# A change to a kernel

A Trainium2 kernel in raw Bass. Each change is traced through the code before it is run; then its result is given, and at the end why.

## The inputs

From the reference program:

~~~python
kernel_name = 'mk_dlrm_tower_d1_rec_r8_f0e18f'
~~~

The reference program's inputs, by name, type and shape:

~~~text
dense_ctx: float32 [512, 16]
ids: int32 [512, 50]
tbl_0: float32 [1250, 16]
tbl_1: float32 [125000, 16]
tbl_2: float32 [125000, 16]
tbl_3: float32 [125000, 16]
tbl_4: float32 [12500, 16]
tbl_5: float32 [125000, 16]
tbl_6: float32 [1000, 16]
tbl_7: float32 [1250, 16]
tbl_8: float32 [125000, 16]
tbl_9: float32 [1000, 16]
tbl_10: float32 [1000, 16]
tbl_11: float32 [125000, 16]
tbl_12: float32 [1250, 16]
tbl_13: float32 [1250, 16]
tbl_14: float32 [1250, 16]
tbl_15: float32 [125000, 16]
tbl_16: float32 [1000, 16]
tbl_17: float32 [1000, 16]
tbl_18: float32 [12500, 16]
tbl_19: float32 [125000, 16]
tbl_20: float32 [125000, 16]
tbl_21: float32 [1250, 16]
tbl_22: float32 [1250, 16]
tbl_23: float32 [12500, 16]
tbl_24: float32 [1250, 16]
tbl_25: float32 [12500, 16]
tbl_26: float32 [1000, 16]
tbl_27: float32 [1000, 16]
tbl_28: float32 [1000, 16]
tbl_29: float32 [1250, 16]
tbl_30: float32 [1250, 16]
tbl_31: float32 [125000, 16]
tbl_32: float32 [1250, 16]
tbl_33: float32 [1250, 16]
tbl_34: float32 [12500, 16]
tbl_35: float32 [12500, 16]
tbl_36: float32 [125000, 16]
tbl_37: float32 [125000, 16]
tbl_38: float32 [1250, 16]
tbl_39: float32 [1000, 16]
tbl_40: float32 [125000, 16]
tbl_41: float32 [12500, 16]
tbl_42: float32 [1000, 16]
tbl_43: float32 [12500, 16]
tbl_44: float32 [1000, 16]
tbl_45: float32 [125000, 16]
tbl_46: float32 [12500, 16]
tbl_47: float32 [1250, 16]
tbl_48: float32 [1250, 16]
tbl_49: float32 [12500, 16]
W_top1: float32 [1241, 512]
b_top1: float32 [512]
W_top2: float32 [512, 256]
b_top2: float32 [256]
W_top3: float32 [256, 1]
~~~

## The kernel

This version passes the check below.

~~~python
import itertools
from contextlib import ExitStack
import numpy as np
import concourse.bass as bass
from concourse import mybir
P = 128
B = 512
TILES = B // P
F = 50
D = 16
W = 2 * D
ROWS = [1250, 125000, 125000, 125000, 12500, 125000, 1000, 1250, 125000, 1000, 1000, 125000, 1250,
        1250, 1250, 125000, 1000, 1000, 12500, 125000, 125000, 1250, 1250, 12500, 1250, 12500, 1000,
        1000, 1000, 1250, 1250, 125000, 1250, 1250, 12500, 12500, 125000, 125000, 1250, 1000, 125000,
        12500, 1000, 12500, 1000, 125000, 12500, 1250, 1250, 12500]
R = 10
SMALL = [f for f in range(F) if ROWS[f] <= R * P]
LARGE = [f for f in range(F) if ROWS[f] > R * P]
SLOTS = SMALL + LARGE
NS = len(SMALL)
NL = len(LARGE)
H1 = 512
H2 = 256
Q = 4
QP = P // Q
SIDE = 64
HJ = QP // 2
J = HJ // 2
CH = 12
GC = CH + 1
XS = 1
YS = XS + CH
MS = YS + CH
HALF = NL // 2
UPPER = NS - 1
MID = UPPER + NS
LATE = MID + CH
COLS = LATE + CH - 1
WIDE = SIDE - 1
XB = COLS - WIDE
TAIL = 4
CUT = YS - TAIL
BC = 4
SC = 3
NBC = -(-NS // BC)
NSC = -(-NS // SC)
ROUND = 1.5 * 2 ** 23
TABLE_PARTS = [(0, SC), (SC, 3 * SC), (3 * SC, 6 * SC), (6 * SC, NS)]
def field_groups(size):
    return [(a, min(a + size, NS)) for a in range(0, NS, size)]
def build_tower(nc, ids, ids_t, extra, small, w1, w2, b2, w3, ident_in, iota_in, out, *tables):
    f32 = mybir.dt.float32
    bf16 = mybir.dt.bfloat16
    i32 = mybir.dt.int32
    ALU = mybir.AluOpType
    ACT = mybir.ActivationFunctionType
    AX = mybir.AxisListType
    ctx = ExitStack()
    with ctx:
        def sb(name, shape, dt=f32):
            return ctx.enter_context(nc.sbuf_tensor(name, shape, dt))
        def ps(name, shape):
            return ctx.enter_context(nc.psum_tensor(name, shape, f32))
        def sem(name):
            return ctx.enter_context(nc.semaphore(name))
        ids_sb = sb("ids_sb", [P, TILES, F], i32)
        ids_t_sb = sb("ids_t_sb", [NS, B], i32)
        ident = sb("ident", [P, P])
        iota = sb("iota", [P, 3 + R])
        table = sb("table", [P, NS, R * D])
        w1_sb = sb("w1_sb", [P, CH, H1])
        w2_sb = sb("w2_sb", [P, H1 // P, H2])
        b2_sb = sb("b2_sb", [1, H2])
        w3_sb = sb("w3_sb", [P, H2])
        ident_bf = sb("ident_bf", [P, P], bf16)
        quot_f = sb("quot_f", [NS, B])
        quot_t = sb("quot_t", [P, B], bf16)
        quot = sb("quot", [P, TILES, NS])
        rem = sb("rem", [P, TILES, NS])
        mask = sb("mask", [P, TILES, NS, R])
        onehot = sb("onehot", [P, 2, NS, P])
        square = sb("square", [P, BC * P])
        picked = sb("picked", [P, 3, SC, D, R])
        fixed = sb("fixed", [P, 2, 2 * NS - 1, W])
        moving = sb("moving", [P, TILES, MS, W])
        scols = sb("scols", [P, 2, QP, COLS])
        mcols = sb("mcols", [P, 2, QP, MS])
        blocks = sb("blocks", [P, 2, QP, MS, Q])
        z = sb("z", [P, TILES, CH, P])
        ones = sb("ones", [1, P])
        h1t = sb("h1t", [P, H1 // P, P])
        h2w = sb("h2w", [P, H2])
        y = sb("y", [P, TILES])
        gram = ps("gram", [P, Q, 512])
        p1 = ps("p1", [P, H1])
        pt = ps("pt", [P, BC * P])
        psm = ps("psm", [P, 2, 512])
        ids_loaded = sem("ids_loaded")
        ids_t_loaded = sem("ids_t_loaded")
        consts_loaded = sem("consts_loaded")
        tables_loaded = [sem(f"tables_loaded{n}") for n in range(len(TABLE_PARTS))]
        w1_loaded = sem("w1_loaded")
        w2_loaded = sem("w2_loaded")
        extra_loaded = sem("extra_loaded")
        cleared = sem("cleared")
        tail_gathered = sem("tail_gathered")
        mid_gathered = [sem(f"mid_gathered{t}") for t in range(TILES)]
        late_gathered = [sem(f"late_gathered{t}") for t in range(TILES)]
        selector_ready = sem("selector_ready")
        quot_ready = sem("quot_ready")
        ones_ready = sem("ones_ready")
        bcast_made = sem("bcast_made")
        bcast_used = sem("bcast_used")
        onehot_ready = sem("onehot_ready")
        rows_made = sem("rows_made")
        rows_used = sem("rows_used")
        folded = sem("folded")
        padded = sem("padded")
        smalls_placed = sem("smalls_placed")
        small_cols = sem("small_cols")
        mid_cols = sem("mid_cols")
        late_cols = sem("late_cols")
        mid_upper = sem("mid_upper")
        late_upper = sem("late_upper")
        zeroed = sem("zeroed")
        mid_blocks = [sem(f"mid_blocks{n}") for n in range(2)]
        late_blocks = [sem(f"late_blocks{n}") for n in range(2)]
        y_made = sem("y_made")
        x_made = sem("x_made")
        y_copied = [sem(f"y_copied{n}") for n in range(2)]
        x_copied = [sem(f"x_copied{n}") for n in range(2)]
        pair_copied = [sem(f"pair_copied{n}") for n in range(2)]
        sums_made = sem("sums_made")
        h1t_ready = sem("h1t_ready")
        tail_sums = [sem(f"tail_sums{k}") for k in range(H1 // P)]
        tail_ready = [sem(f"tail_ready{k}") for k in range(H1 // P)]
        p2_made = sem("p2_made")
        y_ready = sem("y_ready")
        stored = sem("stored")
        dve_step = sem("dve_step")
        block = ctx.enter_context(nc.Block())
        top_mask = iota[:, 2 + R:3 + R]
        def gram_out(bank, cols, j, a, b):
            g = gram[SIDE * (j // HJ):SIDE * (j // HJ) + cols, bank + j % HJ // J, 0:QP * GC]
            return g.rearrange("p (c q j) -> p c q j", c=GC, q=Q)[:, a:b, :, j % J]
        def diagonal(copy, t, q, a, b):
            return copy(blocks[QP * q:QP * (q + 1), t % 2, :, a:b, q], mcols[QP * q:QP * (q + 1), t % 2, :, a:b])
        def unload(copy, t, half, h, bank, a, b, chunk):
            g = gram[SIDE * half:SIDE * half + WIDE, bank:bank + 2, 0:QP * GC].rearrange("p n (c j) -> p c n j", c=GC)
            to = z[SIDE * h:SIDE * h + WIDE, t, chunk:chunk + (b - a) // 2, SIDE * half:SIDE * (half + 1)]
            return copy(to.rearrange("p k (n j) -> p k n j", n=2),
                        g[:, 1 + a:1 + b].rearrange("p (k h) n j -> p k h n j", h=2)[:, :, h])
        def unload_pair(copy, t, half):
            return copy(z[SIDE:SIDE + 1, t, 0, SIDE * half:SIDE * (half + 1)].rearrange("p (n j) -> p n j", n=2),
                        gram[SIDE * half:SIDE * half + 1, 0:2, 0:QP])
        def hidden_sums(t, k):
            if t < TILES - 1:
                return p1[:, P * k:P * (k + 1)]
            return (psm[:, 0, 0:P], psm[:, 1, 0:P], p1[:, 0:P], gram[:, 2, 0:P])[k]
        @block.sync
        def _(sp):
            sp.dma_start(ids_sb[:], ids).then_inc(ids_loaded, 16)
            sp.dma_start(ids_t_sb[:], ids_t).then_inc(ids_t_loaded, 16)
            sp.dma_start(iota[:], iota_in).then_inc(consts_loaded, 16)
            sp.dma_start(ident[:], ident_in).then_inc(consts_loaded, 16)
            for n, (a, b) in enumerate(TABLE_PARTS):
                sp.dma_start(table[:, a:b, :], small.rearrange("p (s c) -> p s c", s=NS)[:, a:b, :]
                             ).then_inc(tables_loaded[n], 16)
            sp.dma_start(w1_sb[:], w1.rearrange("p (c n) -> p c n", c=CH)).then_inc(w1_loaded, 16)
            for side in range(2):
                sp.dma_start(z[SIDE * side + WIDE:SIDE * (side + 1)], extra[side:side + 1]).then_inc(extra_loaded, 16)
            sp.dma_start(w2_sb[:], w2.rearrange("(k p) n -> p k n", p=P)).then_inc(w2_loaded, 16)
            sp.dma_start(b2_sb[:], b2).then_inc(w2_loaded, 16)
            sp.dma_start(w3_sb[:], w3.to_broadcast([P, H2])).then_inc(w2_loaded, 16)
            sp.wait_ge(y_ready, TILES)
            sp.dma_start(out.rearrange("(p t) o -> p (t o)", t=TILES), y[:]).then_inc(stored, 16)
            sp.wait_ge(stored, 16)
        @block.gpsimd
        def _(pool):
            pool.wait_ge(ids_loaded, 16)
            for t in range(TILES):
                for n in range(HALF):
                    nc.gpsimd.indirect_dma_start(
                        moving[:, t, YS + n, 0:D], None, tables[n],
                        bass.IndirectOffsetOnAxis(ap=ids_sb[:, t, NS + n:NS + n + 1], axis=0),
                    ).then_inc(mid_gathered[t], 16)
                for n in range(HALF):
                    nc.gpsimd.indirect_dma_start(
                        moving[:, t, XS + n, 0:D], None, tables[HALF + n],
                        bass.IndirectOffsetOnAxis(ap=ids_sb[:, t, NS + HALF + n:NS + HALF + n + 1], axis=0),
                    ).then_inc(tail_gathered if t == TILES - 1 and XS + n >= CUT else late_gathered[t], 16)
        @block.scalar
        def _(act):
            act.wait_ge(consts_loaded, 32)
            nc.scalar.copy(ident_bf[:], ident[:]).then_inc(selector_ready, 1)
            def onehots(t):
                for u, (a, b) in enumerate(field_groups(BC)):
                    n = NBC * t + u
                    act.wait_ge(bcast_made, n + 1)
                    if n >= 1:
                        act.wait_ge(onehot_ready, n)
                    nc.scalar.activation(square[:, 0:(b - a) * P], pt[:, 0:(b - a) * P], ACT.Square,
                                         bias=iota[:, 1 + R:2 + R]).then_inc(bcast_used, 1)
                    if t >= 2 and u == 0:
                        act.wait_ge(rows_made, NSC * (t - 1))
                    act.wait_ge(bcast_used, n + 1)
                    nc.scalar.activation(onehot[:, t % 2, a:b, :],
                                         square[:, 0:(b - a) * P].rearrange("p (f b) -> p f b", b=P),
                                         ACT.Relu, bias=1.0, scale=-1.0).then_inc(onehot_ready, 1)
                    yield
            def place_smalls(t):
                act.wait_ge(folded, NSC * (t + 1))
                act.wait_ge(padded, 1)
                nc.scalar.copy(moving[:, t, YS:, D:], fixed[:, t % 2, UPPER:UPPER + CH, 0:D]).then_inc(smalls_placed, 1)
                nc.scalar.copy(moving[:, t, 0:YS, D:], fixed[:, t % 2, UPPER + CH + 1:, 0:D]).then_inc(smalls_placed, 1)
                if t >= 2:
                    act.wait_ge(small_cols, t - 1)
                nc.scalar.copy(fixed[:, t % 2, 0:UPPER, D:], fixed[:, t % 2, UPPER + 1:, 0:D]).then_inc(smalls_placed, 1)
            def raise_mid(t):
                act.wait_ge(mid_cols, t + 1)
                if t >= 2:
                    act.wait_ge(y_made, 2 * (t - 1))
                    act.wait_ge(x_made, 2 * (t - 1))
                act.wait_ge(zeroed, 1)
                for q in range(2):
                    diagonal(nc.scalar.copy, t, q, YS, MS).then_inc(mid_blocks[0], 1)
                nc.scalar.activation(scols[:, t % 2, :, MID:LATE], mcols[:, t % 2, :, YS:], ACT.Copy,
                                     scale=top_mask).then_inc(mid_upper, 1)
            def raise_late(t, a, b):
                n = t + (2 if a else 1)
                act.wait_ge(late_cols, n)
                for q in range(2):
                    diagonal(nc.scalar.copy, t, q, a, b).then_inc(late_blocks[0], 1)
                first, last = max(a, XS), min(b, YS - 1)
                if a:
                    act.wait_ge(x_made, 2 * n - 2)
                nc.scalar.activation(scols[:, t % 2, :, LATE + first - XS:LATE + last - XS],
                                     mcols[:, t % 2, :, first:last], ACT.Copy, scale=top_mask).then_inc(late_upper, 1)
            def unload_y(t):
                act.wait_ge(y_made, 2 * (t + 1))
                for h in range(2):
                    unload(nc.scalar.copy, t, 0, h, 2, 0, CH, 0).then_inc(y_copied[0], 1)
            def unload_x(t, a, b):
                act.wait_ge(x_made, 2 * (t + (2 if a else 1)))
                for h in range(2):
                    unload(nc.scalar.copy, t, 0, h, 0, a, b, (CH + a) // 2).then_inc(x_copied[0], 1)
                if not a:
                    act.wait_ge(y_copied[0], 2 * (t + 1))
                    unload_pair(nc.scalar.copy, t, 0).then_inc(pair_copied[0], 1)
            def hidden(t):
                act.wait_ge(sums_made, t + 1)
                if t >= 1:
                    act.wait_ge(p2_made, t)
                nc.scalar.activation(h1t[:], p1[:].rearrange("p (k b) -> p k b", b=P), ACT.Relu).then_inc(h1t_ready, 1)
            def hidden_part(k):
                act.wait_ge(tail_sums[k], 1)
                if k == 0:
                    act.wait_ge(p2_made, TILES - 1)
                nc.scalar.activation(h1t[:, k, :], hidden_sums(TILES - 1, k), ACT.Relu).then_inc(tail_ready[k], 1)
            units = itertools.chain.from_iterable(onehots(t) for t in range(TILES))
            def selectors(count):
                for _ in range(count):
                    next(units)
            selectors(NBC + 2)
            place_smalls(0)
            selectors(3)
            raise_mid(0)
            selectors(2)
            unload_y(0)
            selectors(1)
            raise_late(0, 0, YS)
            place_smalls(1)
            selectors(1)
            unload_x(0, 0, CH)
            selectors(4)
            raise_mid(1)
            selectors(1)
            unload_y(1)
            hidden(0)
            selectors(3)
            place_smalls(2)
            raise_late(1, 0, YS)
            selectors(1)
            unload_x(1, 0, CH)
            selectors(3)
            raise_mid(2)
            hidden(1)
            unload_y(2)
            place_smalls(3)
            raise_late(2, 0, YS)
            unload_x(2, 0, CH)
            hidden(2)
            raise_mid(3)
            unload_y(3)
            raise_late(3, 0, CUT)
            unload_x(3, 0, CH - TAIL)
            raise_late(3, CUT, YS)
            unload_x(3, CH - TAIL, CH)
            hidden_part(0)
            hidden_part(2)
        @block.vector
        def _(dve):
            steps = [0]
            def step(ins):
                steps[0] += 1
                ins.then_inc(dve_step, 1)
                dve.wait_ge(dve_step, steps[0])
            nc.vector.memset(ones[:], 1.0).then_inc(ones_ready, 1)
            step(nc.vector.memset(quot_t[:], 0.0))
            step(nc.vector.memset(fixed[:, :, UPPER:, D:], 0.0))
            step(nc.vector.memset(fixed[:, :, 0:UPPER, 0:D], 0.0))
            nc.vector.memset(moving[:, :, 0, 0:D], 0.0).then_inc(padded, 1)
            dve.wait_ge(ids_t_loaded, 16)
            step(nc.vector.tensor_scalar(quot_f[:], ids_t_sb[:], -(R - 1) / 2, 1.0 / R, ALU.add, ALU.mult))
            nc.vector.tensor_scalar(quot_t[0:NS, :], quot_f[:], ROUND, -ROUND, ALU.add, ALU.add).then_inc(quot_ready, 1)
            dve.wait_ge(ids_loaded, 16)
            step(nc.vector.tensor_scalar(quot[:], ids_sb[:, :, 0:NS], -(R - 1) / 2, 1.0 / R, ALU.add, ALU.mult))
            step(nc.vector.tensor_scalar(quot[:], quot[:], ROUND, -ROUND, ALU.add, ALU.add))
            step(nc.vector.scalar_tensor_tensor(rem[:], quot[:], -float(R), ids_sb[:, :, 0:NS],
                                                ALU.mult, ALU.add))
            for r in range(R):
                ins = nc.vector.tensor_scalar(mask[:, :, :, r], rem[:], float(r), None, ALU.is_equal)
            step(ins)
            nc.vector.memset(blocks[:], 0.0).then_inc(zeroed, 1)
            def fold(t, u):
                m = NSC * t + u
                a, b = field_groups(SC)[u]
                dve.wait_ge(rows_used, m + 1)
                if t >= 2 and u == 0:
                    dve.wait_ge(smalls_placed, 3 * (t - 1))
                nc.vector.tensor_reduce(fixed[:, t % 2, UPPER + a:UPPER + b, 0:D], picked[:, m % 3, 0:b - a], AX.X,
                                        ALU.add).then_inc(folded, 1)
            def pick(t, u):
                m = NSC * t + u
                a, b = field_groups(SC)[u]
                k = b - a
                dve.wait_ge(rows_made, m + 1)
                if m >= 3:
                    dve.wait_ge(folded, m - 2)
                nc.vector.tensor_tensor(picked[:, m % 3, 0:k],
                                        psm[:, m % 2, 0:k * R * D].rearrange("p (f r d) -> p f d r", r=R, d=D),
                                        mask[:, t, a:b, :].unsqueeze(2).to_broadcast([P, k, D, R]),
                                        ALU.mult).then_inc(rows_used, 1)
            def smalls(t, first, last):
                for u in range(first, last):
                    pick(t, u)
                    fold(t, u)
            def turn_smalls(t):
                dve.wait_ge(smalls_placed, 3 * (t + 1))
                if t >= 2:
                    dve.wait_ge(y_made, 2 * (t - 1))
                    dve.wait_ge(x_made, 2 * (t - 1))
                nc.vector.transpose(scols[:, t % 2, :, 0:MID].rearrange("p j s -> p s j"),
                                    fixed[:, t % 2]).then_inc(small_cols, 1)
            def turn_mid(t):
                dve.wait_ge(mid_gathered[t], 16 * HALF)
                nc.vector.transpose(mcols[:, t % 2, :, YS:].rearrange("p j s -> p s j"),
                                    moving[:, t, YS:]).then_inc(mid_cols, 1)
                dve.wait_ge(zeroed, 1)
                dve.wait_ge(mid_cols, t + 1)
                for q in range(2, Q):
                    diagonal(nc.vector.tensor_copy, t, q, YS, MS).then_inc(mid_blocks[1], 1)
            def turn_late(t, a, b):
                if a:
                    dve.wait_ge(tail_gathered, 16 * (b - a))
                else:
                    dve.wait_ge(late_gathered[t], 16 * (b - XS))
                nc.vector.transpose(mcols[:, t % 2, :, a:b].rearrange("p j s -> p s j"),
                                    moving[:, t, a:b]).then_inc(late_cols, 1)
                dve.wait_ge(late_cols, t + (2 if a else 1))
                for q in range(2, Q):
                    diagonal(nc.vector.tensor_copy, t, q, a, b).then_inc(late_blocks[1], 1)
            def unload_y(t):
                dve.wait_ge(y_made, 2 * (t + 1))
                for h in range(2):
                    unload(nc.vector.tensor_copy, t, 1, h, 2, 0, CH, 0).then_inc(y_copied[1], 1)
            def unload_x(t, a, b):
                dve.wait_ge(x_made, 2 * (t + (2 if a else 1)))
                for h in range(2):
                    unload(nc.vector.tensor_copy, t, 1, h, 0, a, b, (CH + a) // 2).then_inc(x_copied[1], 1)
                if not a:
                    dve.wait_ge(y_copied[1], 2 * (t + 1))
                    unload_pair(nc.vector.tensor_copy, t, 1).then_inc(pair_copied[1], 1)
            def hidden_part(k):
                dve.wait_ge(tail_sums[k], 1)
                dve.wait_ge(p2_made, TILES - 1)
                nc.vector.tensor_scalar(h1t[:, k, :], hidden_sums(TILES - 1, k), 0.0, None,
                                        ALU.max).then_inc(tail_ready[k], 1)
            def last_layer(t):
                if t == 0:
                    dve.wait_ge(w2_loaded, 48)
                dve.wait_ge(p2_made, t + 1)
                nc.vector.scalar_tensor_tensor(h2w[:], pt[:, H2 * (t % 2):H2 * (t % 2 + 1)], 0.0, w3_sb[:],
                                               ALU.max, ALU.mult, accum_out=y[:, t:t + 1]).then_inc(y_ready, 1)
            smalls(0, 0, NSC)
            smalls(1, 0, 1)
            turn_smalls(0)
            turn_mid(0)
            smalls(1, 1, 4)
            unload_y(0)
            smalls(1, 4, 6)
            turn_late(0, 0, YS)
            smalls(1, 6, NSC)
            turn_smalls(1)
            unload_x(0, 0, CH)
            smalls(2, 0, 3)
            turn_mid(1)
            smalls(2, 3, 5)
            unload_y(1)
            smalls(2, 5, 8)
            turn_late(1, 0, YS)
            smalls(2, 8, NSC)
            turn_smalls(2)
            unload_x(1, 0, CH)
            smalls(3, 0, 3)
            last_layer(0)
            turn_mid(2)
            smalls(3, 3, 5)
            unload_y(2)
            smalls(3, 5, NSC)
            turn_smalls(3)
            last_layer(1)
            turn_late(2, 0, YS)
            unload_x(2, 0, CH)
            dve.wait_ge(x_made, 4)
            nc.vector.memset(scols[:, 1, :, LATE + CUT - XS:], 0.0).then_inc(cleared, 1)
            turn_mid(3)
            last_layer(2)
            unload_y(3)
            turn_late(3, 0, CUT)
            unload_x(3, 0, CH - TAIL)
            turn_late(3, CUT, YS)
            unload_x(3, CH - TAIL, CH)
            hidden_part(1)
            hidden_part(3)
            last_layer(3)
        @block.tensor
        def _(pe):
            def broadcast(t, u):
                n = NBC * t + u
                a, b = field_groups(BC)[u]
                if n >= 1:
                    pe.wait_ge(bcast_used, n)
                for f in range(a, b):
                    ins = nc.tensor.matmul(pt[:, (f - a) * P:(f - a + 1) * P], ident_bf[:, f:f + 1].to_broadcast([P, P]),
                                           quot_t[:, P * t:P * (t + 1)], start=True, stop=True)
                ins.then_inc(bcast_made, 1)
            def select(t, u):
                m = NSC * t + u
                a, b = field_groups(SC)[u]
                if m >= 2:
                    pe.wait_ge(rows_used, m - 1)
                pe.wait_ge(onehot_ready, NBC * t + -(-b // BC))
                for n, piece in enumerate(TABLE_PARTS):
                    if t == 0 and a == piece[0]:
                        pe.wait_ge(tables_loaded[n], 16)
                for f in range(a, b):
                    ins = nc.tensor.matmul(psm[:, m % 2, (f - a) * R * D:(f - a + 1) * R * D],
                                           onehot[:, t % 2, f, :], table[:, f, :], start=True, stop=True)
                ins.then_inc(rows_made, 1)
            def product_y(t):
                pe.wait_ge(small_cols, t + 1)
                pe.wait_ge(mid_upper, t + 1)
                for n in range(2):
                    pe.wait_ge(mid_blocks[n], 2 * (t + 1))
                    if t >= 1:
                        pe.wait_ge(y_copied[n], 2 * t)
                for j in range(HJ):
                    for half in range(2):
                        g = HJ * half + j
                        ins = nc.tensor.matmul(gram_out(2, WIDE, g, 1, GC), scols[:, t % 2, g, 0:WIDE],
                                               blocks[:, t % 2, g, YS:, :], start=True, stop=True)
                        if j == HJ - 1:
                            ins.then_inc(y_made, 1)
            def product_x(t, a, b):
                n = t + (2 if a else 1)
                pe.wait_ge(late_upper, n)
                if t == TILES - 1 and not a:
                    pe.wait_ge(cleared, 1)
                for half in range(2):
                    pe.wait_ge(late_blocks[half], 2 * n)
                    if t >= 1:
                        pe.wait_ge(x_copied[half], 2 * (n - 1))
                        pe.wait_ge(pair_copied[half], t + (1 if a else 0))
                for j in range(HJ):
                    for half in range(2):
                        g = HJ * half + j
                        ins = nc.tensor.matmul(gram_out(0, WIDE, g, a, b), scols[:, t % 2, g, XB:],
                                               blocks[:, t % 2, g, a:b, :], start=True, stop=True)
                        if j == HJ - 1:
                            ins.then_inc(x_made, 1)
            def chunk_sum(t, c, k, first, last):
                return nc.tensor.matmul(hidden_sums(t, k), w1_sb[:, c, P * k:P * (k + 1)], z[:, t, c, :],
                                        start=first, stop=last)
            def first_layer(t):
                for n in range(2):
                    pe.wait_ge(y_copied[n], 2 * (t + 1))
                if t == 0:
                    pe.wait_ge(w1_loaded, 16)
                    pe.wait_ge(extra_loaded, 32)
                else:
                    pe.wait_ge(h1t_ready, t)
                half = CH // 2
                whole = CH if t < TILES - 1 else CH - TAIL // 2
                order = [*range(1, half), 0, *range(half, CH)]
                for n, c in enumerate(order[:whole]):
                    if c == 0:
                        for side in range(2):
                            pe.wait_ge(pair_copied[side], t + 1)
                            pe.wait_ge(x_copied[side], 2 * (t + 1))
                    if n == 0 and whole == CH:
                        nc.tensor.matmul(p1[:], quot_t[SIDE:SIDE + 1, 0:P], quot_t[SIDE:SIDE + 1, :],
                                         start=True, stop=False)
                    for k in range(H1 // P):
                        ins = chunk_sum(t, c, k, n == 0 and whole < CH, n == CH - 1 and k == H1 // P - 1)
                    if n == CH - 1:
                        ins.then_inc(sums_made, 1)
                    yield
                for k in range(H1 // P if whole < CH else 0):
                    if k == 0:
                        for side in range(2):
                            pe.wait_ge(x_copied[side], 2 * (t + 2))
                    for c in order[whole:]:
                        ins = chunk_sum(t, c, k, False, c == CH - 1)
                    ins.then_inc(tail_sums[k], 1)
                yield
            def chunks(layer, count):
                for _ in range(count):
                    next(layer)
            def second_layer(t):
                if t == 0:
                    pe.wait_ge(w2_loaded, 48)
                    pe.wait_ge(bcast_used, NBC * TILES)
                if t >= 2:
                    pe.wait_ge(y_ready, t - 1)
                sums = pt[:, H2 * (t % 2):H2 * (t % 2 + 1)]
                nc.tensor.matmul(sums, ones[:], b2_sb[:], start=True, stop=False)
                if t < TILES - 1:
                    pe.wait_ge(h1t_ready, t + 1)
                for k in range(H1 // P):
                    if t == TILES - 1:
                        pe.wait_ge(tail_ready[k], 1)
                    ins = nc.tensor.matmul(sums, h1t[:, k, :], w2_sb[:, k, :],
                                           start=False, stop=(k == H1 // P - 1))
                ins.then_inc(p2_made, 1)
            def selections(t, first, last):
                for u in range(first, last):
                    select(t, u)
            pe.wait_ge(selector_ready, 1)
            pe.wait_ge(quot_ready, 1)
            pe.wait_ge(consts_loaded, 32)
            pe.wait_ge(ones_ready, 1)
            broadcast(0, 0)
            broadcast(0, 1)
            select(0, 0)
            broadcast(0, 2)
            select(0, 1)
            broadcast(0, 3)
            select(0, 2)
            broadcast(0, 4)
            selections(0, 3, 5)
            broadcast(0, 5)
            select(0, 5)
            broadcast(0, 6)
            select(0, 6)
            broadcast(1, 0)
            selections(0, 7, NSC)
            broadcast(1, 1)
            select(1, 0)
            broadcast(1, 2)
            select(1, 1)
            broadcast(1, 3)
            select(1, 2)
            broadcast(1, 4)
            select(1, 3)
            broadcast(1, 5)
            select(1, 4)
            broadcast(1, 6)
            product_y(0)
            selections(1, 5, 7)
            layer0 = first_layer(0)
            chunks(layer0, 1)
            broadcast(2, 0)
            chunks(layer0, 1)
            select(1, 7)
            chunks(layer0, 1)
            broadcast(2, 1)
            chunks(layer0, 1)
            select(1, 8)
            chunks(layer0, 1)
            product_x(0, 0, YS)
            broadcast(2, 2)
            selections(2, 0, 2)
            broadcast(2, 3)
            chunks(layer0, 1)
            broadcast(2, 4)
            chunks(layer0, 1)
            broadcast(2, 5)
            chunks(layer0, 1)
            select(2, 2)
            chunks(layer0, 1)
            broadcast(2, 6)
            chunks(layer0, 1)
            select(2, 3)
            chunks(layer0, 1)
            select(2, 4)
            product_y(1)
            chunks(layer0, 1)
            broadcast(3, 0)
            select(2, 5)
            layer1 = first_layer(1)
            chunks(layer1, 1)
            select(2, 6)
            chunks(layer1, 1)
            broadcast(3, 1)
            chunks(layer1, 1)
            broadcast(3, 2)
            chunks(layer1, 1)
            select(2, 7)
            chunks(layer1, 1)
            broadcast(3, 3)
            select(2, 8)
            product_x(1, 0, YS)
            broadcast(3, 4)
            select(3, 0)
            chunks(layer1, 1)
            broadcast(3, 5)
            chunks(layer1, 1)
            broadcast(3, 6)
            select(3, 1)
            chunks(layer1, 2)
            select(3, 2)
            second_layer(0)
            chunks(layer1, 1)
            select(3, 3)
            chunks(layer1, 1)
            select(3, 4)
            chunks(layer1, 1)
            product_y(2)
            selections(3, 5, 7)
            layer2 = first_layer(2)
            chunks(layer2, 1)
            select(3, 7)
            chunks(layer2, 1)
            second_layer(1)
            select(3, 8)
            chunks(layer2, 3)
            product_x(2, 0, YS)
            chunks(layer2, 7)
            second_layer(2)
            product_y(3)
            layer3 = first_layer(3)
            chunks(layer3, 5)
            product_x(3, 0, CUT)
            chunks(layer3, 2)
            product_x(3, CUT, YS)
            chunks(layer3, 4)
            second_layer(3)
def pair_index(i, j):
    return i * (2 * F - i - 1) // 2 + j - i - 1
def weight_rows():
    pairs = F * (F - 1) // 2
    bias, zero = pairs + D, pairs + D + 1
    rows = np.full((P, CH), zero)
    fixed = ([(i, False) for i in range(1, NS)] + [(i, True) for i in range(NS)] + [(i, True) for i in range(NS, F - 1)])
    for first, slots, chunk in ((0, range(YS, MS), 0), (XB, range(XS, YS), CH // 2)):
        for p in range(WIDE):
            i, up = fixed[first + p]
            for n, s in enumerate(slots):
                if up:
                    j = NS + s - YS if s >= YS else NS + HALF + s - XS
                else:
                    j = s - YS if s >= YS else CH + 1 + s
                if (j < i) if not up and s >= YS else (i < j):
                    rows[SIDE * (n % 2) + p, chunk + n // 2] = pair_index(*sorted((SLOTS[i], SLOTS[j])))
    rows[SIDE, 0] = pair_index(*sorted((SLOTS[CH], SLOTS[CH + 1])))
    rows[WIDE] = pairs + np.arange(CH)
    rows[P - 1, :D - CH + 1] = np.append(pairs + np.arange(CH, D), bias)
    return rows
def kernel(**inputs):
    import concourse.bacc as bacc
    from concourse.bass_utils import run_bass_kernel_spmd
    a = {k: np.asarray(v) for k, v in inputs.items()}
    w1 = np.concatenate([a["W_top1"], a["b_top1"][None], np.zeros((1, H1), np.float32)])
    order = np.arange(P).reshape(Q, Q, J).transpose(1, 0, 2).reshape(P)
    ids = a["ids"][:, SLOTS].reshape(P, TILES, F)[order]
    packed = [np.concatenate([a[f"tbl_{f}"].reshape(-1, R * D),
                              np.zeros((P - ROWS[f] // R, R * D), np.float32)]) for f in SMALL]
    dense = np.concatenate([a["dense_ctx"].reshape(P, TILES, D).transpose(2, 1, 0), np.ones((1, TILES, P), np.float32),
                            np.zeros((2 * CH - D - 1, TILES, P), np.float32)])
    arrays = {
        "ids": ids.reshape(P, TILES * F),
        "ids_t": ids[:, :, :NS].transpose(2, 1, 0).reshape(NS, B),
        "extra": dense.reshape(2, CH, TILES, P).transpose(0, 2, 1, 3).reshape(2, TILES * CH * P),
        "small": np.stack(packed, 1).reshape(P, NS * R * D),
        "w1": w1[weight_rows()].reshape(P, CH * H1),
        "w2": a["W_top2"],
        "b2": a["b_top2"][None],
        "w3": a["W_top3"].reshape(1, H2),
        "ident": np.eye(P, dtype=np.float32),
        "iota": np.concatenate([np.arange(P)[:, None], np.tile(np.arange(R), (P, 1)), -np.arange(P)[:, None],
                                (np.arange(P)[:, None] % W < D)], 1).astype(np.float32),
    }
    arrays = {f"in_{name}": np.ascontiguousarray(x) for name, x in arrays.items()}
    nc = bacc.Bacc("TRN2", target_bir_lowering=False, num_devices=1)
    args = []
    for name, x in arrays.items():
        args.append(nc.dram_tensor(name, x.shape, mybir.dt.from_np(x.dtype), kind="ExternalInput").ap())
    out = nc.dram_tensor("y_out", (B, 1), mybir.dt.float32, kind="ExternalOutput").ap()
    tabs = []
    for f in LARGE:
        arrays[f"tbl_{f}"] = x = np.ascontiguousarray(a[f"tbl_{f}"])
        tabs.append(nc.dram_tensor(f"tbl_{f}", x.shape, mybir.dt.from_np(x.dtype), kind="ExternalInput").ap())
    args[2] = args[2].rearrange("p (t c b) -> p t c b", c=CH, t=TILES)
    args[0] = args[0].rearrange("p (t f) -> p t f", t=TILES)
    build_tower(nc, *args, out, *tabs)
    return run_bass_kernel_spmd(nc, [arrays], core_ids=[0]).results[0]["y_out"]
~~~

## The check

Each version is built for the chip and then run in the instruction-level simulator with its race detector on. The run must end, and the outputs must be finite and agree with the reference within bounds. A version can fail by a data race, a semaphore race, a deadlock, NaN or inf, wrong values, a read of memory that it has not written, or a refusal by the build. The simulator fills memory that was never written with NaN and refuses most reads of bytes that still belong to an earlier tile.

## Change 1, to the kernel above

~~~diff
--- before.py
+++ after.py
@@ -88,6 +88,7 @@
         blocks = sb("blocks", [P, 2, QP, MS, Q])
         z = sb("z", [P, TILES, CH, P])
         ones = sb("ones", [1, P])
+        h1 = sb("h1", [P, H1])
         h1t = sb("h1t", [P, H1 // P, P])
         h2w = sb("h2w", [P, H2])
         y = sb("y", [P, TILES])
@@ -131,9 +132,9 @@
         x_copied = [sem(f"x_copied{n}") for n in range(2)]
         pair_copied = [sem(f"pair_copied{n}") for n in range(2)]
         sums_made = sem("sums_made")
+        h1_ready = sem("h1_ready")
+        h1t_made = sem("h1t_made")
         h1t_ready = sem("h1t_ready")
-        tail_sums = [sem(f"tail_sums{k}") for k in range(H1 // P)]
-        tail_ready = [sem(f"tail_ready{k}") for k in range(H1 // P)]
         p2_made = sem("p2_made")
         y_ready = sem("y_ready")
         stored = sem("stored")
@@ -153,10 +154,6 @@
         def unload_pair(copy, t, half):
             return copy(z[SIDE:SIDE + 1, t, 0, SIDE * half:SIDE * (half + 1)].rearrange("p (n j) -> p n j", n=2),
                         gram[SIDE * half:SIDE * half + 1, 0:2, 0:QP])
-        def hidden_sums(t, k):
-            if t < TILES - 1:
-                return p1[:, P * k:P * (k + 1)]
-            return (psm[:, 0, 0:P], psm[:, 1, 0:P], p1[:, 0:P], gram[:, 2, 0:P])[k]
         @block.sync
         def _(sp):
             sp.dma_start(ids_sb[:], ids).then_inc(ids_loaded, 16)
@@ -250,13 +247,12 @@
             def hidden(t):
                 act.wait_ge(sums_made, t + 1)
                 if t >= 1:
+                    act.wait_ge(h1t_made, t)
+                nc.scalar.activation(h1[:], p1[:], ACT.Relu).then_inc(h1_ready, 1)
+                act.wait_ge(h1t_made, t + 1)
+                if t >= 1:
                     act.wait_ge(p2_made, t)
-                nc.scalar.activation(h1t[:], p1[:].rearrange("p (k b) -> p k b", b=P), ACT.Relu).then_inc(h1t_ready, 1)
-            def hidden_part(k):
-                act.wait_ge(tail_sums[k], 1)
-                if k == 0:
-                    act.wait_ge(p2_made, TILES - 1)
-                nc.scalar.activation(h1t[:, k, :], hidden_sums(TILES - 1, k), ACT.Relu).then_inc(tail_ready[k], 1)
+                nc.scalar.copy(h1t[:], p1[:].rearrange("p (k b) -> p k b", b=P)).then_inc(h1t_ready, 1)
             units = itertools.chain.from_iterable(onehots(t) for t in range(TILES))
             def selectors(count):
                 for _ in range(count):
@@ -296,8 +292,7 @@
             unload_x(3, 0, CH - TAIL)
             raise_late(3, CUT, YS)
             unload_x(3, CH - TAIL, CH)
-            hidden_part(0)
-            hidden_part(2)
+            hidden(3)
         @block.vector
         def _(dve):
             steps = [0]
@@ -381,11 +376,6 @@
                 if not a:
                     dve.wait_ge(y_copied[1], 2 * (t + 1))
                     unload_pair(nc.vector.tensor_copy, t, 1).then_inc(pair_copied[1], 1)
-            def hidden_part(k):
-                dve.wait_ge(tail_sums[k], 1)
-                dve.wait_ge(p2_made, TILES - 1)
-                nc.vector.tensor_scalar(h1t[:, k, :], hidden_sums(TILES - 1, k), 0.0, None,
-                                        ALU.max).then_inc(tail_ready[k], 1)
             def last_layer(t):
                 if t == 0:
                     dve.wait_ge(w2_loaded, 48)
@@ -431,8 +421,6 @@
             unload_x(3, 0, CH - TAIL)
             turn_late(3, CUT, YS)
             unload_x(3, CH - TAIL, CH)
-            hidden_part(1)
-            hidden_part(3)
             last_layer(3)
         @block.tensor
         def _(pe):
@@ -489,9 +477,6 @@
                                                blocks[:, t % 2, g, a:b, :], start=True, stop=True)
                         if j == HJ - 1:
                             ins.then_inc(x_made, 1)
-            def chunk_sum(t, c, k, first, last):
-                return nc.tensor.matmul(hidden_sums(t, k), w1_sb[:, c, P * k:P * (k + 1)], z[:, t, c, :],
-                                        start=first, stop=last)
             def first_layer(t):
                 for n in range(2):
                     pe.wait_ge(y_copied[n], 2 * (t + 1))
@@ -501,29 +486,19 @@
                 else:
                     pe.wait_ge(h1t_ready, t)
                 half = CH // 2
-                whole = CH if t < TILES - 1 else CH - TAIL // 2
-                order = [*range(1, half), 0, *range(half, CH)]
-                for n, c in enumerate(order[:whole]):
+                for n, c in enumerate([*range(1, half), 0, *range(half, CH)]):
                     if c == 0:
                         for side in range(2):
                             pe.wait_ge(pair_copied[side], t + 1)
                             pe.wait_ge(x_copied[side], 2 * (t + 1))
-                    if n == 0 and whole == CH:
-                        nc.tensor.matmul(p1[:], quot_t[SIDE:SIDE + 1, 0:P], quot_t[SIDE:SIDE + 1, :],
-                                         start=True, stop=False)
-                    for k in range(H1 // P):
-                        ins = chunk_sum(t, c, k, n == 0 and whole < CH, n == CH - 1 and k == H1 // P - 1)
+                    if t == TILES - 1 and c == CH - TAIL // 2:
+                        for side in range(2):
+                            pe.wait_ge(x_copied[side], 2 * (t + 2))
+                    ins = nc.tensor.matmul(p1[:], z[:, t, c, :], w1_sb[:, c, :],
+                                           start=(n == 0), stop=(n == CH - 1))
                     if n == CH - 1:
                         ins.then_inc(sums_made, 1)
                     yield
-                for k in range(H1 // P if whole < CH else 0):
-                    if k == 0:
-                        for side in range(2):
-                            pe.wait_ge(x_copied[side], 2 * (t + 2))
-                    for c in order[whole:]:
-                        ins = chunk_sum(t, c, k, False, c == CH - 1)
-                    ins.then_inc(tail_sums[k], 1)
-                yield
             def chunks(layer, count):
                 for _ in range(count):
                     next(layer)
@@ -535,11 +510,12 @@
                     pe.wait_ge(y_ready, t - 1)
                 sums = pt[:, H2 * (t % 2):H2 * (t % 2 + 1)]
                 nc.tensor.matmul(sums, ones[:], b2_sb[:], start=True, stop=False)
-                if t < TILES - 1:
-                    pe.wait_ge(h1t_ready, t + 1)
+                pe.wait_ge(h1_ready, t + 1)
                 for k in range(H1 // P):
-                    if t == TILES - 1:
-                        pe.wait_ge(tail_ready[k], 1)
+                    ins = nc.tensor.transpose(p1[:, P * k:P * (k + 1)], h1[:, P * k:P * (k + 1)], ident[:])
+                ins.then_inc(h1t_made, 1)
+                pe.wait_ge(h1t_ready, t + 1)
+                for k in range(H1 // P):
                     ins = nc.tensor.matmul(sums, h1t[:, k, :], w2_sb[:, k, :],
                                            start=False, stop=(k == H1 // P - 1))
                 ins.then_inc(p2_made, 1)
@@ -654,7 +630,7 @@
             product_x(3, 0, CUT)
             chunks(layer3, 2)
             product_x(3, CUT, YS)
-            chunks(layer3, 4)
+            chunks(layer3, 5)
             second_layer(3)
 def pair_index(i, j):
     return i * (2 * F - i - 1) // 2 + j - i - 1
~~~

### Trace

1. The diff, hunk by hunk:
   - It adds SBUF buffer `h1`, [128, 512] fp32, 2048 bytes a partition.
   - It adds semaphores `h1_ready` and `h1t_made`, and removes the lists `tail_sums` and `tail_ready`.
   - It removes the helper `hidden_sums`, which placed tile 3's four sums in `psm`, `p1` and `gram`.
   - Scalar `hidden(t)` becomes Relu `p1`→`h1`, a wait on `h1t_made`, then a copy `p1`→`h1t`. Scalar `hidden_part` goes and `hidden(3)` replaces its two calls.
   - Vector `hidden_part` and its two calls go.
   - `first_layer` swaps operands: `z` is now stationary, `w1_sb[:, c, :]` moves, and one 512-column matmul runs per chunk. The `quot_t` zero matmul, the split tail and the extra `yield` go.
   - `second_layer` waits on `h1_ready`, makes four transposes of `h1` into `p1`, increments `h1t_made`, then waits on `h1t_ready`.
   - The last `chunks(layer3, 4)` becomes 5.

2. Constants. `ROWS` has 26 entries of at most 1280, so NS = 26 and NL = 24. Then NBC = 7, NSC = 9, YS = 13, MS = 25, LATE = 63, COLS = 74. Does `h1` fit? The larger buffers are onehot 26624, blocks 25600, w1_sb 24576, z 24576, scols 18944, table 16640, fixed 13056 and moving 12800 bytes. All SBUF buffers before the change add to 198500 bytes a partition, and 200548 with `h1`. The Trainium skill gives about 208 KiB usable, so about 12,300 bytes remain.

3. Operand legality. `p1[:]` is 512 fp32 columns, exactly one 2 KiB bank. `z[:, t, c, :]` is 128 by 128 and `w1_sb[:, c, :]` is 128 by 512, so the product is batch by hidden, [128, 512]. `h1` holds it with batch on partitions, and a transpose of 128 columns by `ident[:]` gives hidden by batch, which `h1t[:, k, :]` expects. Input and PSUM output are both fp32. The shapes agree.

4. Chunk counts, because a generator that ends early would raise at build. The new generator yields 12 times. Layer 0 is advanced five times before `product_x(0, 0, YS)`, six more times up to `select(2, 4)`, and once after `product_y(1)`: 12. Layer 1: five, then 1+1+2+1+1+1 = 7. Layer 2: 1+1+3+7. Layer 3: 5+2+5. All are 12, so each layer's last chunk is issued and `sums_made` rises once per tile.

5. Accumulation flags. For t = 0 the order is 1..5, 0, 6..11. `start=(n == 0)` falls on c = 1 and stop on c = 11. The start matmul covers all 512 columns of the bank, so the removed zero matmul is not missed. Between those matmuls the tensor queue writes `pt`, `psm` and `gram`, not `p1`. The group stays intact.

6. Reads of `z` in layer 0. Chunks 1 to 5 come from `unload_y`, guarded by `pe.wait_ge(y_copied[n], 2 * (t + 1))`. The extra rows are guarded by `extra_loaded` at 32. Chunk 0 and the x chunks are guarded by `pair_copied` and `x_copied`. For tile 3, chunks 10 and 11 wait at `c == CH - TAIL // 2`, which is c = 10, for `x_copied` 2*5 = 10, and the two unloads reach 8 and then 10. Every chunk has its wait.

7. The new handshake for tile 0. On the scalar queue, `hidden(0)` runs `act.wait_ge(sums_made, 1)`, Relu into `h1` with `h1_ready` to 1, then `act.wait_ge(h1t_made, t + 1)`, here 1. Only afterwards does `nc.scalar.copy(h1t[:], ...)` raise `h1t_ready` to 1. The only increment of `h1t_made` is `ins.then_inc(h1t_made, 1)` inside `second_layer`. So `h1t_ready` cannot reach 1 until the tensor queue has issued and finished the four transposes of `second_layer(0)`. Formerly `h1t_ready` needed only `sums_made`, and no tensor work after it.

8. Does anything on the tensor queue need `h1t_ready` before `second_layer(0)`? `first_layer(t)` still holds `else: pe.wait_ge(h1t_ready, t)`. For t = 1 that is a wait for 1, and generator code runs at its first `next`. The unchanged tensor order is: `product_y(1)`, `chunks(layer0, 1)`, `broadcast(3, 0)`, `select(2, 5)`, `layer1 = first_layer(1)`, `chunks(layer1, 1)`. The call `second_layer(0)` stands much later, after `select(3, 2)` and nine chunks of layer 1. The wait for `h1t_ready` 1 is therefore issued ahead of the transposes it depends on.

9. Could the two queues reach these points at all, or does another wait stop one first? Scalar selector units before `hidden(0)` number 9+3+2+1+1+4+1 = 21. On the tensor side `broadcast(3, 0)` has n = 21 and waits `bcast_used` 21, which those units supply. `select(2, 5)` has b = 18 and needs `onehot_ready` 14 + 5 = 19, also supplied. `product_y(1)` needs `mid_upper` 2 from `raise_mid(1)` and `y_copied` 2 from `unload_y(0)`, both ahead of `hidden(0)`. Scalar reaches `hidden(0)` after `unload_y(1)`, which needs `y_made` 4 from `product_y(1)`; that precedes the stuck wait. Both sides arrive.

10. Can another engine break the cycle? The tensor queue is held at `h1t_ready >= 1`; its only incrementer is the scalar copy. Scalar is held at `h1t_made >= 1`; its only incrementer is the tensor queue beyond its held wait. The Trainium skill says each engine has its own instruction stream and engines synchronize only through semaphores. The reorder it allows on the tensor engine pulls weight loads ahead of running matmuls, while matmuls start and complete in program order. The transposes, themselves matmuls, cannot pass the held matmuls of layer 1. The cycle closes on every schedule.

11. Is there an earlier race on `p1` or `h1`? Relu of tile 0 follows `sums_made` 1, and no tensor write to `p1` can occur until `h1t_ready`. `h1` is written once before the hang. A later order, had it run, has `act.wait_ge(h1t_made, t)` for `h1` reuse and `p2_made` for `h1t` reuse. Nothing fails ahead of the stall.

12. The removed waits of tile 3 on `tail_sums` and `tail_ready` have no remaining users, since `last_layer` waits on `p2_made` and `second_layer` on `h1t_ready`. No undefined name stops the build.

13. Weighing: space, shapes, counts and accumulation hold. The certain fault is the circular wait: layer 1's first chunk waits for tile 0's `h1t` copy, and that copy waits for transposes placed behind that chunk in the same tensor queue. The forecast is a deadlock at tile 1's first layer, with `y_ready` never reaching 4.

Verdict before the run: it deadlocks (chance of passing: 2 in 100).

### Result

The version deadlocked.

~~~text
DeadlockException: Deadlock detected!
simulate(): machine quiescent with 10 timeline(s) still parked — deadlock:
  Core 0: PE waits for ACT, ACT waits for PE.
  Core 0: PE is stuck at I-1309 (Matmult, kernel.py:497): h1t_ready (Sem152) is 0 and must be >= 1. ACT I-507 (TensorCopy, kernel.py:255) would add 1, but ACT is stuck at it; 3 more instructions would add to it.
  Core 0: ACT is stuck at I-507 (TensorCopy, kernel.py:255): h1t_made (Sem151) is 0 and must be >= 1. PE I-1425 (Matmult, kernel.py:515) would add 1, but comes 96 instructions after I-1309, where PE is stuck; 3 more instructions would add to it.
  Core 0: SP is stuck at I-67 (DMACopy, kernel.py:173): y_ready (Sem154) is 0 and must be >= 4. DVE I-859 (TensorScalarPtr, kernel.py:383) would add 1, but comes 28 instructions after I-813, where DVE is stuck; 3 more instructions would add to it.
  Core 0: PL is stuck at I-1746 (EventSemaphore, just after kernel.py:185): barrier_Pool_Activation_PE_DVE_SP_gather (Sem96) is 0 and must be >= 4. ACT I-1737 (Drain, just after kernel.py:255) would add 1, but comes 81 instructions after I-507, where ACT is stuck; 3 more instructions would add to it.
  Core 0: DVE is stuck at I-813 (EventSemaphore, just before kernel.py:335): rows_made (Sem126) is 24 and must be >= 25. PE I-1314 (Matmult, kernel.py:446) would add 1, but comes 4 instructions after I-1309, where PE is stuck; 11 more instructions would add to it.
~~~

## Trying a fix

Steps 7 to 10 found this: PE I-1309 needs `h1t_ready` 1 from ACT I-507, which needs `h1t_made` 1 from PE I-1425, 96 instructions later. The transposes must precede the next layer's queue waits, after the preceding tile's last chunk; `second_layer` can keep its place.

~~~diff
--- before.py
+++ after.py
@@ -503,4 +503,9 @@
                 for _ in range(count):
                     next(layer)
+            def turn_hidden(t):
+                pe.wait_ge(h1_ready, t + 1)
+                for k in range(H1 // P):
+                    ins = nc.tensor.transpose(p1[:, P * k:P * (k + 1)], h1[:, P * k:P * (k + 1)], ident[:])
+                ins.then_inc(h1t_made, 1)
             def second_layer(t):
                 if t == 0:
@@ -511,8 +516,4 @@
                 sums = pt[:, H2 * (t % 2):H2 * (t % 2 + 1)]
                 nc.tensor.matmul(sums, ones[:], b2_sb[:], start=True, stop=False)
-                pe.wait_ge(h1_ready, t + 1)
-                for k in range(H1 // P):
-                    ins = nc.tensor.transpose(p1[:, P * k:P * (k + 1)], h1[:, P * k:P * (k + 1)], ident[:])
-                ins.then_inc(h1t_made, 1)
                 pe.wait_ge(h1t_ready, t + 1)
                 for k in range(H1 // P):
@@ -585,4 +586,5 @@
             broadcast(3, 0)
             select(2, 5)
+            turn_hidden(0)
             layer1 = first_layer(1)
             chunks(layer1, 1)
@@ -615,4 +617,5 @@
             product_y(2)
             selections(3, 5, 7)
+            turn_hidden(1)
             layer2 = first_layer(2)
             chunks(layer2, 1)
@@ -624,4 +627,5 @@
             product_x(2, 0, YS)
             chunks(layer2, 7)
+            turn_hidden(2)
             second_layer(2)
             product_y(3)
@@ -632,4 +636,5 @@
             product_x(3, CUT, YS)
             chunks(layer3, 5)
+            turn_hidden(3)
             second_layer(3)
 def pair_index(i, j):
~~~

Each tile's transposes now follow its last chunk and precede the next use of `p1`. For tile 1 they also precede the `y_copied` wait, whose scalar increments follow `hidden(1)`. The `p2_made` waits of `hidden(1)` to `hidden(3)` are met by `second_layer` calls already queued before the needed point. Counts per tile stay one and no memory is added. The remaining risk is a fault in tiles 1 to 3 that the stall hid; the recount finds none. Chance of passing: 93 in 100.

The patched version passed the check.

The run confirms that the patched version ends with values in bounds; it was not run on a chip. The patch cures the cycle and keeps the change's buffer, operand swap and transposes. For tiles 0 and 1 it moves the transposes from among the next layer's chunks to before that layer's first chunk; for tiles 2 and 3 they move only ahead of the opening of `second_layer`. The cause's "must precede the next layer's queue waits" is too broad: of the waits ahead of layer 1's first chunk only the `h1t_ready` wait demands it, because `unload_y(1)` precedes `hidden(0)`.

## Why change 1 failed

The rule comes from the code and the Trainium skill: each engine runs its own stream, and matmuls keep program order, so a wait must not depend on an increment placed later in its own queue. The first kernel has the same wait in `first_layer`, but its `hidden(0)` needed only `sums_made`.

The code shows a second fault that the stall hid: `second_layer(0)` fell after nine chunks of layer 1, and `second_layer(1)` after two of layer 2, so their transposes would have overwritten an open `p1` sum. PSUM that holds an unfinished sum must not take another output over the same columns. The failing run never got that far, and the patched order avoids it.

A chip would hang too, since the cycle is in the semaphores and queue order themselves.

The trace in hindsight. The forecast was right. Steps 7 and 8 decided it, and steps 9 and 10 showed that both queues arrive and that nothing else can increment.

Step 13 is false where it says that accumulation holds: in the failing order the transposes of `second_layer(0)` and `second_layer(1)` write `p1` inside the open sums of layers 1 and 2, so it holds for layers 0 and 3 only.

Step 5 tested the accumulation for t = 0 only, so this second fault was not named; nor did the try name it, though the patched version lacks it. The failing run settles the cycle; it says nothing of the values that the failing version would have given.

To carry over. When a change makes a ready semaphore depend on new work of the engine that waits for it, check in that engine's issue order that the new work stands before the first such wait, and that its PSUM output neither overwrites the elements of a sum still open nor, as a start, clears that sum's written-bits in the same bank and quadrants.
